# A change to a kernel

A Trainium2 kernel in raw Bass. Each change is traced through the code before it is run; then its result is given, and at the end why.

## The inputs

From the reference program:

~~~python
kernel_name = 'mk_seq_preln_d2_jaxref_r8_bd11f4'
~~~

The reference program's inputs, by name, type and shape:

~~~text
L0_attn_x: float32 [4, 256, 256]
L0_attn_Wqkv: float32 [256, 384]
L0_attn_bqkv: float32 [384]
L0_attn_Wout: float32 [256, 256]
L0_attn_bout: float32 [256]
L0_ffn_gate_w: float32 [32, 256]
L0_ffn_Wg: float32 [32, 256, 96]
L0_ffn_Wu: float32 [32, 256, 96]
L0_ffn_Wd: float32 [32, 96, 256]
L0_ffn_cWg: float32 [16, 256, 128]
L0_ffn_cWu: float32 [16, 256, 128]
L0_ffn_cWd: float32 [16, 128, 256]
L1_attn_w_in: float32 [256, 256]
L1_attn_b_in: float32 [256]
L1_attn_fm_in_w: float32 [1024, 256]
L1_attn_fm_conv_w: float32 [512, 4]
L1_attn_fm_conv_b: float32 [512]
L1_attn_fm_xproj_w: float32 [160, 512]
L1_attn_fm_dt_w: float32 [512, 128]
L1_attn_fm_dt_b: float32 [512]
L1_attn_fm_A_log: float32 [512, 16]
L1_attn_fm_D: float32 [512]
L1_attn_fm_out_w: float32 [256, 512]
L1_attn_bm_in_w: float32 [1024, 256]
L1_attn_bm_conv_w: float32 [512, 4]
L1_attn_bm_conv_b: float32 [512]
L1_attn_bm_xproj_w: float32 [160, 512]
L1_attn_bm_dt_w: float32 [512, 128]
L1_attn_bm_dt_b: float32 [512]
L1_attn_bm_A_log: float32 [512, 16]
L1_attn_bm_D: float32 [512]
L1_attn_bm_out_w: float32 [256, 512]
L1_attn_ln_g: float32 [256]
L1_attn_ln_b: float32 [256]
L1_attn_w_out: float32 [256, 256]
L1_attn_b_out: float32 [256]
L1_ffn_lut: float32 [16]
L1_ffn_gate_idx: int32 [688, 256]
L1_ffn_up_idx: int32 [688, 256]
L1_ffn_down_idx: int32 [256, 688]
~~~

## The kernel

This version passes the check below. Parts that the changes do not touch are left out, as marked.

~~~python
from contextlib import ExitStack
import numpy as np
import concourse.bass as bass
from concourse import mybir
ALU = mybir.AluOpType
ACT = mybir.ActivationFunctionType
AX = mybir.AxisListType
F32 = mybir.dt.float32
F32R = mybir.dt.float32r
U32 = mybir.dt.uint32
I32 = mybir.dt.int32
BF16 = mybir.dt.bfloat16
P = 128
D = 256
KC = D // P
NSEQ, SEQ = 4, 256
T = NSEQ * SEQ
NB = T // P
HALF = 512
NH = T // HALF
# ... lines 21 to 26 left out
NEXP, TOPK, INTER = 32, 4, 96
# ... lines 28 to 43 left out
DI, DS, DCONV, DTR = 512, 16, 4, 128
DB = DI // P
PADC = DCONV - 1
# ... lines 47 to 57 left out
class Core:
# ... lines 59 to 79 left out
    def over(self, name, shape, under, dt=F32, skip=0):
        assert skip + np.prod(shape[1:]) * 4 <= self.size[under.name] and self.size[under.name] % 32 == 0
        return self.nc.alloc_sbuf_tensor_at(name, shape, dt, offset=self.at[under.name] + skip)
# ... lines 83 to 91 left out
def constants(c, g):
    nc = c.nc
    s_set, s_const = c.sem("s_set"), c.sem("s_const")
    with nc.Block() as block:
        @block.gpsimd
        def _(e):
# ... lines 98 to 100 left out
            e.memset(g.zero[:, :], 0.0).then_inc(s_const, 1)
# ... lines 102 to 105 left out
def layernorm(c, g, name, src, feat, loads=None, beside=None, xn=None, table=None):
# ... lines 107 to 109 left out
    with ExitStack() as ctx:
# ... lines 111 to 116 left out
        with nc.Block() as block:
# ... lines 118 to 149 left out
            def _(e):
# ... lines 151 to 155 left out
                e.activation(feat[:, 0, :], ps[:, 0, :], ACT.Copy).then_inc(s_ev, 1)
# ... lines 157 to 163 left out
def attention(c, g, wt, beside):
    nc = c.nc
    sem = c.sem
    s_k, s_q, s_v, s_kh, s_kl, s_qh, s_ql, s_z, s_se, s_ma, s_pk, s_ea, s_ed, s_xb = map(
# ... lines 168 to 175 left out
    SCORES, NORMAL, TURN, VALUES, PROJECT, RESIDUAL = 1, 2, 4, 5, 6, 8
    with ExitStack() as ctx:
# ... lines 178 to 185 left out
        only = c.sb(ctx, "only", [P, 2])
# ... lines 187 to 203 left out
        PER_STEP = [range(FIRST, FIRST + 1), range(FIRST + 1, FIRST + 3), range(FIRST + 3, FIRST + 5),
# ... lines 205 to 207 left out
        bank = [t % 4 if t < FIRST + 8 else 1 for t in range(len(pieces))]
# ... lines 209 to 231 left out
        with nc.Block() as block:
# ... lines 233 to 236 left out
            def _(e):
# ... lines 238 to 241 left out
                for part in range(2):
                    for again in range(2):
                        to = selk[:, part, :, :].rearrange("p r (a s d) -> p r a s d", a=2, s=4)
                        e.tensor_copy(to[:, :, :, 2 * part + again, :], g.ident[0:KV, 0:KV].rearrange(
                            "p (r a d) -> p r a d", a=2, d=HD)).then_inc(s_se, 1)
                for part in range(2):
                    for again in range(2):
                        to = selq[:, part, :, :].rearrange("p r (a s d) -> p r a s d", a=2, s=4)
                        e.tensor_copy(to[:, :, :, 2 * again + part, :], g.ident[:, :].rearrange(
                            "p (r a d) -> p r a d", a=2, d=HD)).then_inc(s_se, 1)
                e.wait_ge(wt.at_in, wt.at_n)
                e.tensor_tensor(g.x[:, :, :], g.x[:, :, :],
                                wt.bout[:, :].unsqueeze(1).broadcast_to([P, NB, D]), ALU.add).then_inc(s_xb, 1)
# ... lines 255 to 287 left out
            def _(e):
                def copied(t):
                    e.wait_ge(s_ed if t % 2 else s_ea, t // 2 + 1)
                def rows(ps, w):
                    for h in range(NH):
                        for k in range(KC):
                            mm = e.matmul(ps[:, half(h)], w[:, k, :], g.feat[:, k, half(h)], start=k == 0,
                                          stop=k == KC - 1)
                    return mm
                def pack(t):
# ... lines 298 to 305 left out
                    elif what == "k":
# ... lines 307 to 318 left out
                rows(kvps, wt.wkv).then_inc(s_k, 1)
                for i in range(KC):
                    rows(qps[i], wt.wq[:, :, i * P:(i + 1) * P]).then_inc(s_q, 1)
# ... lines 322 to 367 left out
                def step(b, i):
                    if at := unit(b, i, SCORES):
                        scores(*at)
                    if isinstance(b, int) and b == 0:
                        for t in PER_STEP[i] if i < len(PER_STEP) else ():
                            pack(t)
                        if i == TURN or i == U - 1:
                            done = PER_STEP[TURN][0] if i == TURN else len(pieces)
                            copied(done - 1)
                            copied(done - 2)
# ... lines 378 to 443 left out
            def _(e):
                def unpack(t):
# ... lines 446 to 449 left out
                    if what == "k":
                        _, p, h = pieces[t]
                        for a in range(2):
                            i = e.activation(kk[:, p, a, half(h)], at, ACT.Copy, scale=only[:, a:a + 1])
                        i.then_inc(s_ea, 1)
                    elif what == "v":
                        e.activation(v[:, :, :], at.rearrange("p (n w) -> p n w", n=NB), ACT.Copy).then_inc(s_ea, 1)
                    else:
                        _, p, h, j = pieces[t]
                        e.activation(qs[:, p, j, half(h)], at, ACT.Copy).then_inc(s_ea, 1)
# ... lines 460 to 470 left out
                def second_copy(n, u, s):
                    if u % 2:
                        e.wait_ge(s_pt, START + n + 1)
                        e.wait_ge(s_pv, START + n - 1)
                        e.activation(pT[:, u % 2, 1, :, :], tps[:, 1, :, :], ACT.Copy).then_inc(s_pa, 1)
                def exps(n, u, s):
                    e.wait_ge(s_mx, START + n + 1)
                    e.wait_ge(s_pt, START + n - (START - 1))
                    for gg in range(GROUPS):
                        a = e.activation(prob[:, u % NP, gg, :], sps[:, u % 2, gg, :], ACT.Exp,
# ... lines 481 to 483 left out
                def heads_out(q, qb):
                    e.wait_ge(s_pv, START + (q + 1) * HJ)
                    e.wait_ge(s_op, START + q - 1)
                    e.activation(oT[:, qb, :, :].rearrange("p k t -> p (k t)"), ops[:, 0:HP * P],
                                 ACT.Copy).then_inc(s_oe, 1)
# ... lines 489 to 501 left out
def experts(c, g, dram, wt, ctx):
# ... lines 503 to 516 left out
    s_tx, s_xc, s_gu, s_si, s_wm, s_ws, s_a, s_ta, s_ac, s_d, s_yc = map(
        sem, [f"ex_{n}" for n in "tx xc gu si wm ws a ta ac d yc".split()])
# ... lines 519 to 522 left out
    lut_i = c.over("lut_i", [P, LUTW], wring, I32, skip=4 * (PSLOTS - 8) * PAIR_W)
# ... lines 524 to 528 left out
    def temporary(name, shape, dt=F32):
        nonlocal taken
        made = c.over(name, shape, wring, dt, skip=taken)
# ... lines 532 to 535 left out
    xp, me, mask, t1, t2, e1m, key = (temporary(n, [P, NB, NEXP]) for n in ("xp", "me", "mask", "t1", "t2", "e1m", "key"))
# ... lines 537 to 544 left out
    apart = c.over("apart", [P, TOPK, P], lt, skip=4 * T)
# ... lines 546 to 562 left out
    wm, ws = c.sb(ctx, "wm", [P, 2, 2, NEXP]), c.sb(ctx, "wsc", [P, 2, 2])
    a = c.over("a", [P, 2, 2, P], g.feat)
    aT = c.over("aT", [P, 2, 2, P], g.feat, skip=4 * 512)
    y = c.over("y", [P, YB, D], g.feat, skip=4 * 1024)
# ... lines 567 to 573 left out
    rows = [P, TOPK, NB // NH, D]
    g.rows_at, g.w_at = c.at[wring.name] + ROWS_SKIP, c.at[wring.name] + W_SKIP
    g.rows0 = c.over("rows_sum0", rows, wring, skip=ROWS_SKIP)
    g.wh = c.over("wh_in", [P, KC, 2 * DI], wring, F32R, skip=W_SKIP)
    g.wl = c.over("wl_in", [P, KC, 2 * DI], wring, F32R, skip=W_SKIP + 8 * KC * DI)
    win = c.over("win_raw", [P, KC, 2 * DI], wring, skip=4 * 4 * PAIR_W)
# ... lines 580 to 609 left out
    def load_rows(e, parts):
        for i in range(TILES - YB, TILES):
            e.wait_ge(s_sc[i % YB], 16 * (i // YB + 1))
        for j in parts:
            e.dma_start(g.rows0[:, j, :, :], dram["ys"][j * ROWS:j * ROWS + HALF, :]
                        .rearrange("(n p) d -> p n d", p=P)).then_inc(g.rows_in[j], 16)
    with nc.Block() as block:
# ... lines 617 to 643 left out
        def _(e):
# ... lines 645 to 647 left out
            for b in range(NB // 2):
                e.wait_ge(s_tp, b + 1)
                e.activation(g.feat[:, :, 2 * b * P:(2 * b + 2) * P], turned[b].rearrange("p (k t) -> p k t", k=KC),
                             ACT.Copy).then_inc(s_ft, 1)
            e.wait_ge(wt.late_in, wt.late_n)
            e.wait_ge(s_lt, 1)
            e.activation(lT[:, 0:HALF], ltps[:, 0, :], ACT.Copy).then_inc(s_lT, 1)
            for k in range(KC):
                e.activation(gw[:, k, :], wt.w_out[:, k, :], ACT.Identity, scale=wt.ln[:, 0, k:k + 1]).then_inc(s_gw, 1)
            e.wait_ge(s_1d, 1)
            for k in range(KC):
                e.activation(off[:, k, :], mean[:, :], ACT.Identity, scale=wt.ln[:, 1, k:k + 1]).then_inc(s_of, 1)
            e.wait_ge(s_sh, 1)
            e.activation(xp[:, :, :], xp[:, :, :], ACT.Exp).then_inc(s_ex, 1)
# ... lines 662 to 666 left out
            for i, n in enumerate(range(NB - BY_ACT, NB)):
# ... lines 668 to 672 left out
                for j in range(TOPK):
                    e.activation(place_of[:, n, j, :], apart[:, j, :], ACT.Relu, bias=1.0, scale=-1.0).then_inc(s_ap, 1)
            e.wait_ge(lut_in, 16)
            for k in range(LUTK):
                w = min((k + 1) * LCH, LUTW)
                e.activation(lut_n[:, k * LCH:w], lut_i[:, k * LCH:w], ACT.Copy).then_inc(s_lf, 1)
            def copy_x(t):
# ... lines 680 to 682 left out
                e.activation(xT[:, t % 2, :], xps[:, t % 2, 0:D], ACT.Copy).then_inc(s_xc, 1)
# ... lines 684 to 692 left out
            def copy_a(t):
# ... lines 694 to 696 left out
                e.activation(aT[:, t % 2, :, :].rearrange("p k t -> p (k t)"), aps[:, t % 2, 0:2 * P],
                             ACT.Copy).then_inc(s_ac, 1)
            def copy_y(t):
# ... lines 700 to 702 left out
                e.activation(y[:, t % YB, :], yps[:, t % 2, 0:D], ACT.Copy).then_inc(s_yc, 1)
# ... lines 704 to 716 left out
        def _(e):
# ... lines 718 to 744 left out
            e.tensor_tensor(xp[:, :, :], lg[:, :, 0:NEXP], m8[:, :, TOPK:TOPK + 1].broadcast_to([P, NB, NEXP]),
# ... lines 746 to 751 left out
            e.scalar_tensor_tensor(me[:, :, :], rest[:, :, 0:NEXP], -HIGH, xp[:, :, :], ALU.is_equal,
# ... lines 753 to 843 left out
            def chosen(t):
# ... lines 845 to 853 left out
                e.tensor_reduce(ws[:, b, :], wm[:, b, :, :], AX.X, ALU.add).then_inc(s_ws, 1)
            def hidden(t):
                b = t % 2
                if t >= NEXP:
                    e.wait_ge(s_ws, t - NEXP + 1)
                    w1, w2 = ws[:, b, 0:1], ws[:, b, 1:2]
# ... lines 860 to 1056 left out
PSTEP = 2 * DS
SSTEP = 2 * PSTEP
STEPS = NSEG * SSTEP
BROWS, CROWS = 3, 5
UPAIRS, CBUF, PBUF, DABUF, HBUF = 3, 4, 3, 3, 4
# ... lines 1062 to 1073 left out
class Side:
    def __init__(self, program):
        self.program, self.due = program, -1
    def advance(self, step):
        while self.due <= step:
            self.due = next(self.program, NEVER)
    def finish(self):
        self.advance(NEVER - 1)
# ... lines 1082 to 1099 left out
def mamba_weights(c, dram, dr, w):
# ... lines 1101 to 1106 left out
    e.dma_start(w.A[:, :, :], chunks("A_log")).then_inc(w.ready, 16)
# ... lines 1108 to 1112 left out
def dt_weights(e, dram, dr, sc):
    e.dma_start(sc.xp[:, :, :], dram[dr + "_xproj_wT"].rearrange("(k p) n -> p k n", p=P)).then_inc(sc.xp_in, 16)
    e.dma_start(sc.dtw[:, :], dram[dr + "_dt_wT"]).then_inc(sc.xp_in, 16)
def mamba(c, g, dram, wt, ws, acc, hh, hl, xn, sc, first_weights):
    nc = c.nc
    sem = lambda n: c.sem("mb_" + n)
    by_seq = lambda ap: ap.rearrange("p (b s) -> p b s", s=SEQ)
# ... lines 1120 to 1124 left out
    s_pad, s_A, s_dg, s_res, s_lh, s_ll = map(sem, "pad A dg res lh ll".split())
    s_x, s_raw, s_c, s_cv, s_z, s_zc, s_xi, s_sz = map(sem, "x raw c cv z zc xi sz".split())
    s_tap, s_cs = sem("tap"), sem("cs")
    s_nt = sem("nt")
    s_xb, s_bcc, s_bc, s_xl, s_lr, s_dm, s_ab, s_e1, s_ln, s_mx, s_dt, s_dtc, s_u = map(
# ... lines 1130 to 1132 left out
    s_da, s_ub, s_sc, s_hv, s_hp, s_av, s_ap, s_sk, s_g, s_om, s_oa = map(
        sem, "da ub sc hv hp av ap sk g om oa".split())
    xi, sz, dt, u, raw, e1 = sc.xi, sc.sz, sc.dt, sc.u, sc.raw, sc.e1
    RB, RC, uB, hS, hV, hP = sc.RB, sc.RC, sc.uB, sc.hS, sc.hV, sc.hP
    with ExitStack() as ctx:
        ya = [c.ps(ctx, f"ya{i}", [P, HALF]) for i in range(2)]
        da = [c.ps(ctx, f"da{i}", [P, HALF]) for i in range(DABUF)]
        S0, S1, S2 = (c.ps(ctx, f"side{i}", [P, HALF]) for i in range(3))
        DTB = [S1, S0, S2, S2]
        LB = [S2, S0]
        OB = [S0, S2]
        XB = [S0, S1]
        INB = [[S0, S1], [S2, da[0]]]
        TB = [ya, da[1:]]
# ... lines 1147 to 1150 left out
        GZ = [[ya[0], ya[1], da[1], da[2]], [S0, S1, S2, S0], [S2] * DB, [S2] * DB]
# ... lines 1152 to 1155 left out
        def in_rows(e, k, m, to, done):
            terms = [(wp, x, q) for q in range(KC) for wp, x in ((sc.wh, hh), (sc.wh, hl), (sc.wl, hh))]
            for i, (wp, x, q) in enumerate(terms):
                if i == 3:
                    yield
                mm = e.matmul(to[:, :], wp[:, q, m * P:(m + 1) * P], x[:, q, half_of(k)], start=i == 0,
                              stop=i == len(terms) - 1)
            mm.then_inc(done, 1)
        def x_tensor(e, k, m):
            if m:
                e.wait_ge(s_raw, DB * k + m)
            else:
                e.wait_ge(s_u, DB * (k - 1) + 2)
                e.wait_ge(s_dtc, DB * (k - 1) + 2)
                e.wait_ge(s_zc, DB * k)
            yield from in_rows(e, k, m, S0, s_x)
        def conv_tensor(e, k, m):
# ... lines 1173 to 1175 left out
            for t in range(PADC):
# ... lines 1177 to 1179 left out
                mm = e.matmul(S1[:, :], sc.dg[:, m, t, :], raw[:, m % 2, :, o:o + SEQ], start=False, stop=t == PADC - 1,
                              skip_group_check=True)
            mm.then_inc(s_c, 1)
        def project_tensor(e, k):
# ... lines 1184 to 1187 left out
            if k > 1:
                yield 2
                dt_tensor(e, k - 1, 2)
# ... lines 1191 to 1193 left out
            if k == 1:
                sum_tensor(e, 0, 2)
# ... lines 1196 to 1200 left out
            if k > 1:
                sum_tensor(e, k - 1, 2)
# ... lines 1203 to 1209 left out
            dt_tensor(e, k - 1, 3)
# ... lines 1211 to 1213 left out
            sum_tensor(e, k - 1, 3)
        def gate_tensor(e, k, dues):
            for m in range(DB):
                if k > 1:
                    e.wait_ge(s_oa, KC * (k - 1)) if m == 0 else e.wait_ge(s_zc, DB * k + m)
                elif m == 0:
                    e.wait_ge(s_raw, 2 * DB)
                elif m == 1:
                    e.wait_ge(s_cv, DB)
                elif m == 2:
                    e.wait_ge(s_u, DB)
                    e.wait_ge(s_dtc, DB)
                else:
                    e.wait_ge(s_zc, DB + 1)
                for _ in in_rows(e, k, DB + m, GZ[k][m], s_z):
                    yield dues[m] + 1
                if m < DB - 1:
                    yield dues[m + 1]
        def rows_tensor(e, k, t0):
            e.wait_ge(sc.xp_in, 32 * (k // 2 + 1))
            e.wait_ge(s_xi, DB + k)
            e.wait_ge(s_cv, DB * k)
            if k == 1:
                e.wait_ge(s_zc, DB + 2)
            for q in range(DB):
                mm = e.matmul(S1[0:2 * DS, :], sc.xp[:, q, DTR:DTR + 2 * DS], xi[:, k % 2, q, :], start=q == 0,
                              stop=q == DB - 1)
                if q == DB - 1:
                    mm.then_inc(s_xb, 1)
                yield t0 + q + 1
            e.wait_ge(s_raw, DB * (k + 1))
            if k == 1:
                e.wait_ge(s_zc, 2 * DB)
            else:
                e.wait_ge(s_oa, KC * (k - 2) + 1)
            for q in range(DB):
                mm = e.matmul(S0[:, :], sc.xp[:, q, 0:DTR], xi[:, k % 2, q, :], start=q == 0, stop=q == DB - 1)
                if q == DB - 1:
                    mm.then_inc(s_xl, 1)
                yield t0 + DB + q + 1
# ... lines 1254 to 1260 stand in the diff
                if k:
                    e.wait_ge(s_zc, DB * (k + 1))
            elif d == 3:
                e.wait_ge(s_u, DB * k + 3)
                e.wait_ge(s_dtc, DB * k + 3)
            e.matmul(DTB[d][:, :], sc.dtw[:, d * P:(d + 1) * P], sc.dtr[:, :], start=True, stop=True).then_inc(s_dm, 1)
        def sum_tensor(e, k, d):
            e.wait_ge(s_mx, DB * k + d + 1)
            e.wait_ge(s_ln, DB * k + d + 1)
            e.matmul(DTB[d][:, :], g.ident[:, :], u[:, d, :], start=False, stop=True,
                     skip_group_check=True).then_inc(s_dt, 1)
        def out_tensor(e, k, m, t0):
            w = ws[k // 2]
            if m == 0:
                e.wait_ge(s_g, DB * (k + 1))
                e.wait_ge(s_raw, DB * min(k + 3, NSEG))
                e.wait_ge(s_zc, DB * (k + 2))
            else:
                e.wait_ge(s_u, DB * (k + 2))
                e.wait_ge(s_dtc, DB * (k + 2))
            for q in range(DB):
                mm = e.matmul(OB[m][:, :], w.out[:, q, m * P:(m + 1) * P], sz[:, k % 2, q, :], start=q == 0,
                              stop=q == DB - 1)
                if q == DB - 1:
                    mm.then_inc(s_om, 1)
                yield t0 + q + 1
        def last_out_tensor(e):
            k = NSEG - 1
            w = ws[k // 2]
            yield 48
            e.wait_ge(s_g, DB * k + 2)
            e.wait_ge(s_oa, KC * k)
            for m in range(KC):
                for q in range(2):
                    e.matmul(LB[m][:, :], w.out[:, q, m * P:(m + 1) * P], sz[:, k % 2, q, :], start=q == 0, stop=False,
                             skip_group_check=True)
                    yield 49 + 2 * m + q
            yield NEVER - 1
# ... lines 1299 to 1305 left out
        def dt_tensors(e, k):
            yield 46
            dt_tensor(e, k, 0)
            yield 47
            dt_tensor(e, k, 1)
            yield 53
            sum_tensor(e, k, 0)
            yield 54
            sum_tensor(e, k, 1)
# ... lines 1315 to 1317 left out
        def side_tensor(e, seg):
            k = seg + 1
            if k == NSEG:
                yield 2
                dt_tensor(e, seg, 2)
                yield 10
                sum_tensor(e, seg, 2)
                yield 17
                dt_tensor(e, seg, 3)
# ... lines 1327 to 1329 left out
                sum_tensor(e, seg, 3)
# ... lines 1331 to 1345 left out
        def split_scalar(e, i):
# ... lines 1347 to 1349 left out
            e.activation(S2[:, :].rearrange("p (k n) -> p k n", k=KC), sc.win[:, :, p], ACT.Copy).then_inc(s_wp, 1)
            e.activation(sc.wh[:, :, p], sc.win[:, :, p], ACT.Copy).then_inc(s_wh, 1)
        def copy_x(e, k, m):
# ... lines 1353 to 1355 left out
            elif k == 1:
                e.wait_ge(s_cs, (DCONV - 1) * DB)
            e.activation(raw[:, m % 2, :, PADC:PADC + SEQ], by_seq(S0[:, :]), ACT.Copy).then_inc(s_raw, 1)
        def copy_conv(e, k, m):
# ... lines 1360 to 1362 left out
            e.activation(xi[:, k % 2, m, :], S1[:, :], ACT.Copy).then_inc(s_cv, 1)
        def newest_tap(e, k, m):
            e.wait_ge(s_raw, DB * k + m + 1)
            if m:
                e.wait_ge(s_cv, DB * (k - 1) + m)
            w = ws[k // 2]
            e.activation(by_seq(S1[:, :]), raw[:, m % 2, :, PADC:PADC + SEQ], ACT.Identity, bias=w.cvb[:, m:m + 1],
                         scale=w.cvw[:, m, PADC:DCONV]).then_inc(s_nt, 1)
        def copy_z(e, k, m):
            e.wait_ge(s_z, DB * k + m + 1)
            if m == 0 and k > 1:
                e.wait_ge(s_om, KC * (k - 1))
            e.activation(sz[:, k % 2, m, :], GZ[k][m][:, :], ACT.Copy).then_inc(s_zc, 1)
        def skip(e, pair, b):
            seg, d = pair // 2, 2 * (pair % 2) + b
            if pair:
                e.wait_ge(s_xi, DB + seg)
                e.wait_ge(s_g, 2 * pair - 1 + b)
            else:
                e.wait_ge(s_xi, b + 1)
                e.wait_ge(s_zc, b + 1)
            e.activation(ya[b][:, :], xi[:, seg % 2, d, :], ACT.Identity,
                         scale=ws[seg // 2].Dv[:, d:d + 1]).then_inc(s_sk, 1)
        def skip_scalar(e, seg):
            for i in range(2):
                for b in range(2):
                    if seg or i:
                        yield i * PSTEP + GATE_AT + b
                        skip(e, 2 * seg + i, b)
        def diagonals(e, m):
            e.wait_ge(s_c, DB)
            for t in range(PADC):
                e.activation(sc.dg[:, m, t, :], g.ident[:, :], ACT.Identity,
                             scale=ws[1].cvw[:, m, t:t + 1]).then_inc(s_dg, 1)
        def silu_x(e, k):
            e.wait_ge(s_cv, DB * k)
            e.activation(xi[:, k % 2, :, :], xi[:, k % 2, :, :], ACT.Silu).then_inc(s_xi, 1)
        def silu_z(e, k):
            e.wait_ge(s_zc, DB * (k + 1))
            e.activation(sz[:, k % 2, :, :], sz[:, k % 2, :, :], ACT.Silu).then_inc(s_sz, 1)
        def copy_rows(e, k):
# ... lines 1404 to 1410 stand in the diff
        def copy_low_rank(e, k):
# ... lines 1412 to 1418 stand in the diff
                e.wait_ge(s_bc, 16 * (k + 1))
            e.activation(e1[:, d % 2, :], DTB[d][:, :], ACT.Abs, bias=ws[k // 2].dtb[:, d:d + 1]).then_inc(s_ab, 1)
            e.activation(u[:, d, :], DTB[d][:, :], ACT.Relu, bias=ws[k // 2].dtb[:, d:d + 1]).then_inc(s_mx, 1)
        def exp(e, k, d):
            e.wait_ge(s_ab, DB * k + d + 1)
            e.activation(e1[:, d % 2, :], e1[:, d % 2, :], ACT.Exp, scale=-1.0).then_inc(s_e1, 1)
        def log(e, k, d):
            e.wait_ge(s_mx, DB * k + d + 1)
            e.wait_ge(s_e1, DB * k + d + 1)
            e.activation(DTB[d][:, :], e1[:, d % 2, :], ACT.Ln, bias=1.0).then_inc(s_ln, 1)
        def keep_dt(e, k, d):
            e.wait_ge(s_u, DB * k + d + 1)
            e.activation(dt[:, d, :], DTB[d][:, :], ACT.Copy).then_inc(s_dtc, 1)
        def silu_input(e, k):
            silu_x(e, k)
            if k == 1:
                e.wait_ge(s_zc, DB)
# ... lines 1436 to 1452 stand in the diff
            newest_tap(e, k, 0)
            yield 10
            copy_x(e, k, 1)
            yield 13
            copy_conv(e, k, 0)
            newest_tap(e, k, 1)
            yield 15
            copy_x(e, k, 2)
            yield 18
            copy_conv(e, k, 1)
            newest_tap(e, k, 2)
            yield 20
            copy_x(e, k, 3)
            yield 23
            copy_conv(e, k, 2)
            newest_tap(e, k, 3)
            yield 24
            parts(e, k - 1, 3)
            yield 25
            exp(e, k - 1, 3)
            yield 26
            log(e, k - 1, 3)
            yield 28
            copy_conv(e, k, 3)
            yield 31
            keep_dt(e, k - 1, 3)
            yield 33
            silu_input(e, k)
        def first_block_scalar(e):
            yield 3
            parts(e, 0, 2)
            yield 4
            exp(e, 0, 2)
            yield 5
            log(e, 0, 2)
            yield 11
            keep_dt(e, 0, 2)
        def first_gate_scalar(e):
            for due, m in ((31, 0), (35, 1), (39, 2), (41, 3)):
# ... lines 1492 to 1495 left out
        def first_rows_scalar(e):
# ... lines 1497 to 1510 left out
            copy_low_rank(e, 1)
# ... lines 1512 to 1514 left out
            parts(e, 1, 0)
            yield 53
            exp(e, 1, 0)
            parts(e, 1, 1)
            yield 54
            exp(e, 1, 1)
            split_scalar(e, 1)
            yield 55
            log(e, 1, 0)
            yield 56
            log(e, 1, 1)
# ... lines 1526 to 1528 left out
            keep_dt(e, 1, 0)
            yield 62
            keep_dt(e, 1, 1)
            split_scalar(e, 3)
        def begin_scalar(e, seg):
# ... lines 1534 to 1540 left out
            parts(e, seg, 2)
            yield 11
            exp(e, seg, 2)
            yield 12
            log(e, seg, 2)
            yield 20
            keep_dt(e, seg, 2)
        def middle_scalar(e, seg):
# ... lines 1549 to 1559 left out
            copy_low_rank(e, k)
# ... lines 1561 to 1563 left out
            parts(e, k, 0)
            yield 53
            exp(e, k, 0)
            parts(e, k, 1)
            yield 54
            exp(e, k, 1)
            yield 55
            log(e, k, 0)
            yield 56
            log(e, k, 1)
# ... lines 1574 to 1578 left out
            keep_dt(e, k, 0)
            yield 62
            keep_dt(e, k, 1)
        def last_scalar(e):
            yield from begin_scalar(e, NSEG - 1)
            yield 23
            parts(e, NSEG - 1, 3)
            yield 24
            exp(e, NSEG - 1, 3)
            yield 25
            log(e, NSEG - 1, 3)
            yield 31
            keep_dt(e, NSEG - 1, 3)
            yield from table_scalar(e)
        def table_scalar(e):
            for i, p in enumerate(LPARTS):
                yield 34 + 2 * i
                e.activation(sc.lh[:, p], g.lutw[:, p], ACT.Copy).then_inc(s_lh, 1)
# ... lines 1597 to 1613 left out
        def input_vector(e, k, d):
            e.wait_ge(s_dt, DB * k + d + 1)
            e.tensor_tensor(u[:, d, :], DTB[d][:, :], xi[:, k % 2, d, :], ALU.mult).then_inc(s_u, 1)
# ... lines 1617 to 1648 left out
        with nc.Block() as block:
            @block.sync
            def _(e):
                for j in range(TOPK):
                    e.dma_start(sc.parts[1][:, j, :, :], dram["ys"][j * ROWS + HALF:j * ROWS + T, :]
                                .rearrange("(n p) d -> p n d", p=P)).then_inc(s_ys[TOPK + j], 16)
                first_weights()
                mamba_weights(c, dram, "bm", ws[1])
                rows = STEPS // 2
                row = lambda r, at: dram["bc"][at + r % DS:at + r % DS + 1, half_of(r // (SSTEP // 2))].broadcast_to([P, HALF])
                for i in range(rows + BEHIND):
                    if i < rows:
# ... lines 1661 to 1666 left out
                    if r >= 0:
# ... lines 1668 to 1670 left out
                        e.dma_start(RC[:, r % CROWS, :], row(r, DS)).then_inc(s_rc[r % CROWS], 16)
            @block.gpsimd
            def _(e):
                e.memset(raw[:, :, :, 0:PADC], 0.0).then_inc(s_pad, 1)
                e.memset(raw[:, :, :, PADC + SEQ:], 0.0).then_inc(s_pad, 1)
                e.memset(sc.zero[:, :], 0.0).then_inc(s_pad, 1)
# ... lines 1677 to 1680 left out
                for r in range((STEPS + LATE) // 2):
                    if 2 * r < STEPS:
                        seg, pair, d = place(2 * r)[:3]
                        if r % DS == 0:
                            e.wait_ge(s_u, DB * seg + d + 2) if r else e.wait_ge(s_u, 1)
# ... lines 1686 to 1688 left out
                        if r == 0:
                            e.tensor_tensor(uB[:, 0, 0, :], u[:, 0, :], RB[:, 0, :], ALU.mult).then_inc(s_uf, 1)
                            e.wait_ge(s_u, 2)
                            e.tensor_tensor(uB[:, 0, 1, :], u[:, 1, :], RB[:, 0, :], ALU.mult).then_inc(s_ub, 1)
                            continue
# ... lines 1694 to 1706 left out
            def _(e):
# ... lines 1708 to 1711 left out
                def features(h):
                    for k in range(KC):
                        e.wait_ge(s_tp, KC * h + k + 1)
                        e.activation(g.feat[:, k, half_of(h)], TB[h][k][:, :], ACT.Copy).then_inc(s_ft, 1)
                def gelu(h, m):
                    hs = half_of(h)
                    e.wait_ge(s_in, KC * h + m + 1)
                    e.activation(acc[:, m, hs], INB[h][m][:, :], ACT.Gelu, bias=wt.b_in[:, m:m + 1]).then_inc(s_h, 1)
                    e.wait_ge(s_h, KC * h + m + 1)
                    e.activation(hh[:, m, hs], acc[:, m, hs], ACT.Copy).then_inc(s_hh, 1)
                root(0)
                e.preload_act_table_set("gelu_and_others")
                features(0)
                gelu(0, 0)
                gelu(0, 1)
                e.preload_act_table_set("sqrt_and_others")
                root(1)
                e.preload_act_table_set("gelu_and_others")
                e.wait_ge(s_pad, 3)
                e.wait_ge(ws[0].ready, ws[0].count)
                def take(m):
                    e.wait_ge(s_x, m + 1)
                    if m >= 2:
                        e.wait_ge(s_cs, (DCONV - 1) * (m - 1))
                    e.activation(raw[:, m % 2, :, PADC:PADC + SEQ], by_seq(XB[m % 2][:, :]), ACT.Copy).then_inc(s_raw, 1)
                    e.activation(xi[:, 0, m, :], XB[m % 2][:, :], ACT.Identity, bias=ws[0].cvb[:, m:m + 1],
                                 scale=ws[0].cvw[:, m, PADC:DCONV]).then_inc(s_tap, 1)
                def silu(m):
                    e.wait_ge(s_cs, (DCONV - 1) * (m + 1))
                    e.activation(xi[:, 0, m, :], xi[:, 0, m, :], ACT.Silu).then_inc(s_xi, 1)
                def silu_gate(m):
                    e.wait_ge(s_z, m + 1)
                    e.activation(sz[:, 0, m, :], GZ[0][m][:, :], ACT.Silu).then_inc(s_zc, 1)
                take(0)
                take(1)
                features(1)
                gelu(1, 0)
                take(2)
                gelu(1, 1)
                take(3)
                e.preload_act_table_set("silu_and_others")
                silu(0)
                silu(1)
                silu(2)
# ... lines 1756 to 1764 stand in the diff
                    e.wait_ge(s_A, 2 * i + 1)
                    e.activation(w.A[:, :, :], w.A[:, :, :], ACT.Copy, scale=-1.0).then_inc(s_A, 1)
                first_dt_scalar(e)
                side = None
                for n in range(STEPS):
                    seg, pair, d, b, r = place(n)
                    if n % SSTEP == 0:
# ... lines 1772 to 1778 stand in the diff
                        if on_pool(n - DABUF):
                            e.wait_ge(s_sc, n - DABUF + 1)
                        else:
                            e.wait_ge(s_hv, vector_steps(n - DABUF + 1))
                    to, first = by_seq(da[n % DABUF][:, :]), 0 if seg < 2 else SEQ - 1
                    rest = slice(1, SEQ) if seg < 2 else slice(0, SEQ - 1)
                    stays = n >= DABUF and on_pool(n - DABUF) and place(n - DABUF)[0] // 2 == seg // 2
                    if not stays:
# ... lines 1787 to 1794 stand in the diff
            def _(e):
                def product(n):
                    k, r = vector_steps(n), place(n)[4]
                    e.wait_ge(s_rc[r % CROWS], 16 * (r // CROWS + 1))
                    if k >= CBUF:
                        e.wait_ge(s_av, k - CBUF + 1)
                    e.wait_ge(s_sc, n + 1)
                    e.tensor_tensor(hV[:, k % CBUF, :], da[n % DABUF][:, :], RC[:, r % CROWS, :],
                                    ALU.mult).then_inc(s_hv, 1)
                def gate(pair, b):
                    last, seg, d = (pair + 1) * PSTEP, pair // 2, 2 * (pair % 2) + b
                    e.wait_ge(s_av, vector_steps(last - 1 + b))
                    e.wait_ge(s_ap, pool_steps(last))
                    e.wait_ge(s_sz, seg) if seg else e.wait_ge(s_s0, 1) if pair else e.wait_ge(s_zc, 2)
                    e.tensor_tensor(sz[:, seg % 2, d, :], ya[b][:, :], sz[:, seg % 2, d, :], ALU.mult).then_inc(s_g, 1)
                def sums(h):
                    at = slice(h * HB, (h + 1) * HB)
                    for j in range(TOPK):
                        e.wait_ge(s_ys[h * TOPK + j], 16)
                        if j:
                            e.wait_ge(s_yx[h], j)
                        e.tensor_tensor(g.x[:, at, :], g.x[:, at, :], sc.parts[h][:, j, :, :], ALU.add).then_inc(s_yx[h], 1)
                    e.wait_ge(s_yx[h], TOPK)
                def statistics(h):
                    for n in range(h * HB, (h + 1) * HB):
                        e.bn_stats(g.stats[:, n, :], g.x[:, n, :]).then_inc(s_st, 1)
                    e.wait_ge(s_st, (h + 1) * HB)
                    for n in range(h * HB, (h + 1) * HB):
                        e.bn_aggr(mv[:, n, :], g.stats[:, n, :]).then_inc(s_ag, 1)
                    b = slice(h * HB, (h + 1) * HB)
                    e.wait_ge(s_ag, (h + 1) * HB)
                    e.tensor_scalar(sm[:, 0, b], mv[:, b, 1], EPS, None, ALU.add).then_inc(s_va, 1)
                def normal(h):
                    var, sd, r, q = (sm[:, i, h * HB:(h + 1) * HB] for i in range(4))
                    e.wait_ge(s_sd, h + 1)
                    e.reciprocal(r, sd).then_inc(s_in1, 1)
                    e.wait_ge(s_in1, 5 * h + 1)
                    e.tensor_tensor(q, r, r, ALU.mult).then_inc(s_in1, 1)
                    e.wait_ge(s_in1, 5 * h + 2)
# ... lines 1834 to 1854 left out
                e.wait_ge(ws[0].ready, ws[0].count)
                for m in range(DB):
                    e.wait_ge(s_raw, m + 1)
                    e.wait_ge(s_tap, m + 1)
                    to = by_seq(xi[:, 0, m, :])
                    for t in range(PADC):
                        e.wait_ge(s_cs, PADC * m + t)
                        e.scalar_tensor_tensor(to, raw[:, m % 2, :, t:t + SEQ], ws[0].cvw[:, m, t:t + 1], to, ALU.mult,
                                               ALU.add).then_inc(s_cs, 1)
                for m in range(DB):
                    for t in range(PADC):
                        e.tensor_scalar(sc.dg[:, m, t, :], g.ident[:, :], ws[0].cvw[:, m, t:t + 1], None,
# ... lines 1867 to 1870 left out
                side = None
                for n in range(STEPS):
                    seg, pair, d, b, r = place(n)
                    if n % SSTEP == 0:
                        if side:
                            side.finish()
                        side = Side(side_vector(e, seg))
# ... lines 1878 to 1880 left out
                    e.wait_ge(s_da, 2 * n + 2)
                    e.wait_ge(s_ub, r + 1) if n else e.wait_ge(s_uf, 1)
                    way = slice(None) if seg < 2 else slice(None, None, -1)
                    a = da[n % DABUF]
                    if on_pool(n):
                        k = pool_steps(n)
                        if k >= HBUF:
                            e.wait_ge(s_hp, k - HBUF + 1)
                        e.tensor_tensor_scan(hS[:, k % HBUF, way], a[:, way], uB[:, r % UPAIRS, b, way], 0.0,
                                             ALU.mult, ALU.add).then_inc(s_sc, 1)
                    else:
                        e.tensor_tensor_scan(a[:, way], a[:, way], uB[:, r % UPAIRS, b, way], 0.0,
                                             ALU.mult, ALU.add).then_inc(s_sc, 1)
                    if n and not on_pool(n - 1):
                        product(n - 1)
                    side.advance(n % SSTEP)
                side.finish()
                product(STEPS - 1)
                for i in range(3):
                    table_vector(e, i)
                gate(STEPS // PSTEP - 1, 0)
                gate(STEPS // PSTEP - 1, 1)
                for i in range(3, len(LPARTS)):
                    table_vector(e, i)
                for m in range(KC):
                    out_vector(e, NSEG - 1, m)
            @block.tensor
            def _(e):
                def add(n, at, done):
                    return e.matmul(ya[n % 2][:, :], g.ident[:, :], at, start=False, stop=False,
                                    skip_group_check=True).then_inc(done, 1)
                def turn(h):
                    for k in range(KC):
                        for n in range(HB):
                            b = h * HB + n
                            e.wait_ge(s_xn, b + 1)
                            mm = e.transpose(TB[h][k][:, n * P:(n + 1) * P], xn[:, b, k * P:(k + 1) * P], g.ident[:, :])
                        mm.then_inc(s_tp, 1)
                def inputs(h, m):
                    for k in range(KC):
                        e.wait_ge(s_ft, KC * h + k + 1)
                        mm = e.matmul(INB[h][m][:, :], wt.w_in[:, k, m * P:(m + 1) * P], g.feat[:, k, half_of(h)],
                                      start=k == 0, stop=k == KC - 1)
                    mm.then_inc(s_in, 1)
# ... lines 1925 to 1937 stand in the diff
                e.wait_ge(s_wl, XPARTS)
                e.wait_ge(s_hl, KC)
                for m in range(DB):
                    if m == 2:
                        turn(1)
                    if m >= 2:
                        inputs(1, m - 2)
                        e.wait_ge(s_tap, m - 1)
                    else:
                        e.wait_ge(s_h, m + 1)
                    whole(in_rows(e, 0, m, XB[m % 2], s_x))
                e.wait_ge(s_wl, len(WPARTS))
                for m in range(2):
# ... lines 1951 to 1965 stand in the diff
                        side = Side(side_tensor(e, seg))
                    side.advance(pair % 2 * PSTEP + AHEAD)
                    begun = 0
                    for i, n in enumerate(summed(pair)):
                        if n % 2 == begun and begun < 2:
                            e.wait_ge(s_sk, 2 * pair + begun + 1)
                            begun += 1
                        if on_pool(n):
                            k = pool_steps(n)
                            e.wait_ge(s_hp, k + 1)
                            add(n, hP[:, k % PBUF, :], s_ap)
                        else:
                            k = vector_steps(n)
                            e.wait_ge(s_hv, k + 1)
                            add(n, hV[:, k % CBUF, :], s_av)
                        side.advance(pair % 2 * PSTEP + i + AHEAD)
                    if pair % 2:
                        side.finish()
def finish(c, g, out, wt, acc, lh, ll):
    nc = c.nc
    sem = lambda n: c.sem("fo_" + n)
    s_t, s_z, s_bs, s_ag, s_va, s_ln, s_r, s_nw, s_x, s_xn, s_tp, s_hi, s_lo = map(
        sem, "t z bs ag va ln r nw x xn tp hi lo".split())
    s_g, s_u, s_si, s_a, s_ah, s_al, s_y, s_xo, s_o = map(sem, "g u si a ah al y xo o".split())
    M, HB = len(FB), NB // NH
    tables = [(h, m) for h in range(NH) for m in range(M)]
    def views(w):
        bounds = np.cumsum([0, KC * FM, KC * FM, KC * BW, M * D])
        return [w[:, a:b].rearrange("p (k n) -> p k n", k=n) for a, b, n in zip(bounds, bounds[1:], (KC, KC, KC, M))]
    with ExitStack() as ctx:
        (gh, uh, bh, dh), (gl, ul, bl, dl) = views(lh), views(ll)
        xh, xl = (c.sb(ctx, n, [P, KC, T], F32R) for n in ("ff_xh", "ff_xl"))
        xn = c.sb(ctx, "ff_xn", [P, NB, D])
        st, mv = c.sb(ctx, "fo_st", [P, 2, NB, 6]), c.sb(ctx, "fo_mv", [P, 2, NB, 2])
        va, ri, qq = (c.sb(ctx, n, [P, 2, NB]) for n in ("fo_va", "fo_ri", "fo_qq"))
        si, a = c.sb(ctx, "ff_si", [P, 2, HALF]), c.sb(ctx, "ff_a", [P, 2, HALF])
        ah, al = (c.sb(ctx, n, [P, M, T], F32R) for n in ("ff_ah", "ff_al"))
        pt = [c.ps(ctx, f"fo_t{h}", [P, HB, D]) for h in range(NH)]
        pz = [c.ps(ctx, f"fo_z{h}", [P, HB, D]) for h in range(NH)]
# ... lines 2005 to 2010 left out
        with nc.Block() as block:
            @block.tensor
            def _(e):
# ... lines 2014 to 2020 left out
                def gates(i):
# ... lines 2022 to 2034 left out
                    for j, (wh, wl, sem) in enumerate(((gh, gl, s_g), (uh, ul, s_u))):
# ... lines 2036 to 2077 left out
            def _(e):
                def variance(l, h, count, done):
# ... lines 2080 to 2082 left out
                    e.wait_ge(s_ag, done * HB)
# ... lines 2084 to 2116 left out
                def act(i):
# ... lines 2118 to 2124 left out
                    else:
                        e.wait_ge(s_u, i + 1 - h)
# ... lines 2127 to 2167 left out
            def _(e):
                def inverse(l, h, count):
# ... lines 2170 to 2173 left out
                    e.activation(r, r, ACT.Exp, scale=-0.5).then_inc(s_r, 1)
                def high_x(h):
                    for k in range(KC):
                        e.wait_ge(s_tp, h * KC + k + 1)
                        e.activation(xh[:, k, half_of(h)], turned[h][:, k, :], ACT.Copy).then_inc(s_hi, 1)
# ... lines 2179 to 2185 left out
                def high(i):
# ... lines 2187 to 2189 left out
                    e.activation(ah[0:r, m, half_of(h)], a[0:r, i % 2, :], ACT.Copy).then_inc(s_ah, 1)
# ... lines 2191 to 2214 left out
def build(nc, dram, out):
    with ExitStack() as ctx:
# ... lines 2217 to 2224 left out
        g.zero = c.sb(ctx, "zero_rows", [P, XROW])
        dram["xs"] = nc.dram_tensor("x_rows", (ROWS, XROW), F32, kind="Internal").ap()
        dram["ys"] = nc.dram_tensor("y_rows", (TOPK * ROWS, D), F32, kind="Internal").ap()
        dram["bc"] = nc.dram_tensor("bc_rows", (2 * DS, T), F32, kind="Internal").ap()
# ... lines 2229 to 2256 left out
        def later_loads():
# ... lines 2258 to 2267 left out
            e.dma_start(dram["xs"][T:ROWS, :], g.zero[:, :]).then_inc(wt.zero_in, 16)
# ... lines 2269 to 2278 left out
        lh, ll = (c.over(n, [P, LUTW], place_of_table, F32R, skip=4 * i * LUTW) for i, n in enumerate(("lut_h", "lut_l")))
        with ExitStack() as mm:
            wf, wb, sc = Shared(), Shared(), Shared()
            for w, dr in ((wf, "fm"), (wb, "bm")):
                w.A, w.Dv = c.sb(mm, dr + "_A", [P, DB, DS]), c.sb(mm, dr + "_Dv", [P, DB])
# ... lines 2284 to 2287 left out
            def in_place(name, shape, dt=F32):
                nonlocal at
                at += 4 * int(np.prod(shape[1:]))
                return c.over(name, shape, place_of_table, dt, skip=at - 4 * int(np.prod(shape[1:])))
# ... lines 2292 to 2294 left out
            sc.xp, sc.dtw = in_place("wxp", [P, DB, DTR + 2 * DS]), in_place("wdt", [P, DI])
# ... lines 2296 to 2299 left out
            sc.xi, sc.sz = (c.sb(mm, n, [P, 2, DB, HALF]) for n in ("xi", "sz"))
# ... lines 2301 to 2304 left out
            parts = [P, TOPK, NB // NH, D]
            assert c.at[sc.hS.name] == c.at[sc.hV.name] + c.size[sc.hV.name] + c.size[sc.hP.name]
            assert g.rows_at == c.at[sc.sz.name]
            sc.parts = [g.rows0,
                        nc.alloc_sbuf_tensor_at("rows_sum1", parts, F32, offset=c.at[sc.hV.name])]
            sc.zero = c.sb(mm, "zero", [P, NHS])
            sc.dtr, sc.e1 = c.over("dtr", [P, HALF], g.feat), c.over("e1", [P, 2, HALF], g.feat, skip=8 * HALF)
            sc.bcr = c.over("bcr", [2 * DS, HALF], g.feat, skip=12 * HALF)
# ... lines 2313 to 2372 left out
~~~

## The check

Each version is built for the chip and then run in the instruction-level simulator with its race detector on. The run must end, and the outputs must be finite and agree with the reference within bounds. A version can fail by a data race, a semaphore race, a deadlock, NaN or inf, wrong values, a read of memory that it has not written, or a refusal by the build. The simulator fills memory that was never written with NaN and refuses most reads of bytes that still belong to an earlier tile.

## Change 1, to the kernel above

~~~diff
--- before.py
+++ after.py
@@ -1254,7 +1254,11 @@
         def dt_tensor(e, k, d):
             if d == 0:
                 e.wait_ge(s_lr, k + 1)
-                e.wait_ge(s_bcc, k + 1)
+                if k:
+                    e.wait_ge(s_bcc, k + 1)
+            elif d == 1:
+                if k == 0:
+                    e.wait_ge(s_bcc, 1)
             elif d == 2:
                 if k == 1:
                     e.wait_ge(s_wl, 2 * len(WPARTS))
@@ -1404,7 +1408,7 @@
             e.wait_ge(s_xb, k + 1)
             if k:
                 e.wait_ge(s_ln, DB * k)
-            e.activation(sc.bcr[:, :], S1[0:2 * DS, :], ACT.Copy).then_inc(s_bcc, 1)
+            e.activation(sc.bcr[:, :], (S1 if k else S0)[0:2 * DS, :], ACT.Copy).then_inc(s_bcc, 1)
         def send_rows(e, k):
             e.wait_ge(s_bcc, k + 1)
             e.dma_start(dram["bc"][:, half_of(k)], sc.bcr[:, :]).then_inc(s_bc, 16)
@@ -1412,7 +1416,7 @@
             e.wait_ge(s_xl, k + 1)
             if k:
                 e.wait_ge(s_dm, DB * k)
-            e.activation(sc.dtr[:, :], S0[:, :], ACT.Copy).then_inc(s_lr, 1)
+            e.activation(sc.dtr[:, :], (S0 if k else S1)[:, :], ACT.Copy).then_inc(s_lr, 1)
         def parts(e, k, d):
             e.wait_ge(s_dm, DB * k + d + 1)
             if d == 1:
@@ -1436,17 +1440,23 @@
                 e.activation(sz[:, 0, 2:DB, :], sz[:, 0, 2:DB, :], ACT.Silu).then_inc(s_s0, 1)
             e.preload_act_table_set("natural_log_exp_and_others")
         def first_dt_scalar(e):
+            parts(e, 0, 0)
+            exp(e, 0, 0)
+            log(e, 0, 0)
             copy_rows(e, 0)
             send_rows(e, 0)
-            copy_low_rank(e, 0)
-            for d in range(2):
-                parts(e, 0, d)
-                exp(e, 0, d)
-            for d in range(2):
-                log(e, 0, d)
+            e.wait_ge(s_A, 4)
+            e.wait_ge(s_dt, 1)
+            e.activation(by_seq(da[0][:, :])[:, :, 0], sc.zero[:, :], ACT.Copy).then_inc(s_da, 1)
+            e.activation(by_seq(da[0][:, :])[:, :, 1:], by_seq(DTB[0][:, :])[:, :, 1:], ACT.Exp,
+                         scale=ws[0].A[:, 0, 0:1]).then_inc(s_da, 1)
+            keep_dt(e, 0, 0)
+            parts(e, 0, 1)
+            exp(e, 0, 1)
+            log(e, 0, 1)
             for m in range(2, DB):
                 copy_z(e, 0, m)
-            keep_dt(e, 0, 0)
+            keep_dt(e, 0, 1)
         def project_scalar(e, k):
             yield 7
             copy_x(e, k, 0)
@@ -1756,9 +1766,8 @@
                 silu(3)
                 silu_gate(0)
                 silu_gate(1)
-                skip(e, 0, 0)
-                skip(e, 0, 1)
                 e.preload_act_table_set("natural_log_exp_and_others")
+                copy_low_rank(e, 0)
                 for i, w in enumerate(ws):
                     e.wait_ge(w.ready, w.count)
                     e.activation(w.A[:, :, :], w.A[:, :, :], ACT.Exp).then_inc(s_A, 1)
@@ -1772,7 +1781,9 @@
                         if side:
                             side.finish()
                         side = Side(side_scalar(e, seg))
-                        e.wait_ge(s_A, 4)
+                    if n == 0:
+                        side.advance(0)
+                        continue
                     if n % PSTEP < 2:
                         e.wait_ge(s_dtc, DB * seg + d + 1)
                     if n >= DABUF:
@@ -1787,8 +1798,9 @@
                         e.activation(to[:, :, first], sc.zero[:, :], ACT.Copy).then_inc(s_da, 1)
                     e.activation(to[:, :, rest], by_seq(dt[:, d, :])[:, :, rest], ACT.Exp,
                                  scale=ws[seg // 2].A[:, d, r % DS:r % DS + 1]).then_inc(s_da, 2 if stays else 1)
-                    if n == 0:
-                        keep_dt(e, 0, 1)
+                    if n == 1:
+                        skip(e, 0, 0)
+                        skip(e, 0, 1)
                     side.advance(n % SSTEP)
                 side.finish()
             @block.vector
@@ -1925,13 +1937,16 @@
                 def whole(program):
                     for _ in program:
                         pass
+                def low_rank():
+                    for q in range(DB):
+                        e.wait_ge(s_xi, q + 1)
+                        mm = e.matmul(S1[:, :], sc.xp[:, q, 0:DTR], xi[:, 0, q, :], start=q == 0, stop=q == DB - 1)
+                    mm.then_inc(s_xl, 1)
                 def rows(q):
-                    e.wait_ge(s_xi, q + 1)
-                    for to, w, done in ((S1[0:2 * DS, :], sc.xp[:, q, DTR:DTR + 2 * DS], s_xb),
-                                        (S0[:, :], sc.xp[:, q, 0:DTR], s_xl)):
-                        mm = e.matmul(to, w, xi[:, 0, q, :], start=q == 0, stop=q == DB - 1)
-                        if q == DB - 1:
-                            mm.then_inc(done, 1)
+                    mm = e.matmul(S0[0:2 * DS, :], sc.xp[:, q, DTR:DTR + 2 * DS], xi[:, 0, q, :], start=q == 0,
+                                  stop=q == DB - 1)
+                    if q == DB - 1:
+                        mm.then_inc(s_xb, 1)
                 turn(0)
                 inputs(0, 0)
                 inputs(0, 1)
@@ -1951,15 +1966,18 @@
                     whole(in_rows(e, 0, DB + m, GZ[0][m], s_z))
                 e.wait_ge(sc.xp_in, 32)
                 e.wait_ge(s_tap, DB)
-                for m in range(DB):
+                low_rank()
+                rows(0)
+                dt_tensor(e, 0, 0)
+                for m in range(1, DB):
                     rows(m)
+                sum_tensor(e, 0, 0)
+                dt_tensor(e, 0, 1)
                 e.wait_ge(s_h, KC * NH)
-                for d in range(DB - 1):
-                    dt_tensor(e, 0, d)
                 for m in range(2, DB):
                     whole(in_rows(e, 0, DB + m, GZ[0][m], s_z))
-                for d in range(2):
-                    sum_tensor(e, 0, d)
+                sum_tensor(e, 0, 1)
+                dt_tensor(e, 0, 2)
                 for pair in range(STEPS // PSTEP):
                     seg = pair // 2
                     if pair % 2 == 0:
~~~

### Trace

1. The hunks in order.
 - `dt_tensor`: for k=0 the `s_bcc` wait moves from d=0 to d=1.
 - `copy_rows`: for k=0 it reads S0[0:32] instead of S1.
 - `copy_low_rank`: for k=0 it reads S1 instead of S0.
 - `first_dt_scalar`: reordered. d=0 is finished first, and step 0's `da[0]` is built from `DTB[0]` (S1) after `s_A` 4 and `s_dt` 1. `keep_dt(e, 0, 1)` moves here.
 - Scalar prologue: both pair-0 skips leave, and `copy_low_rank(e, 0)` comes before the A exponentials.
 - Step loop: `s_A` wait removed, and n=0 does only `side.advance(0)`. The skips follow n=1.
 - Tensor: `low_rank()` goes into S1 and `rows` into S0. The dt and sum calls for d=0 and d=1 are interleaved with these, and dt d=2 comes last.

2. Are S0 and S1 free when the new matmuls start? Their earlier content is the x rows in `XB = [S0, S1]`, read by `take`. The tensor queue passes `e.wait_ge(s_tap, DB)` first, and each `s_tap` follows the `raw` copy from the same bank on Scalar. `low_rank` waits for `s_xi` 1..4, so `rows` needs no wait of its own. Closed.

3. Bank contents, traced.
 - `low_rank` fills S1 and raises `s_xl` to 1. Scalar copies S1 to `dtr` and raises `s_lr` to 1.
 - `rows(0)` writes S0[0:32]. `dt_tensor(e, 0, 0)` waits for `s_lr` 1 and then overwrites S1, so the copy out is over.
 - `rows(1..3)` finish S0 and raise `s_xb` to 1. `copy_rows` reads S0 and raises `s_bcc` to 1. `dt_tensor(e, 0, 1)` waits for that before it writes S0 with start=True.
 - The open group in S0 is not touched by start=True in S1, because the Trainium skill's PSUM page limits the clear to the bank and quadrants written.

 The swapped banks agree.

4. Does the shared feature space break? `dtr` takes bytes 0..2047 of `g.feat`, `e1` takes 4096..8191 and `bcr` takes 6144..8191, so `bcr` equals `e1[:, 1]`. `parts(e, 0, 0)` uses only `e1[:, 0]`. `parts` at d=1 waits for `s_bc` 16, which follows the DMA that reads `bcr`. The projection matmuls that read `feat` ended before `gelu(1, 1)` passed its `s_in` wait. Closed.

5. Is there a cycle?
 - Scalar's `parts(e,0,0)` needs `s_dm` 1, which needs `s_lr` 1, already given. `log` gives `s_ln` 1. `copy_rows` needs `s_xb` 1, given by `rows(3)`, which Tensor issues before waiting for anything else.
 - `sum_tensor(e,0,0)` needs `s_mx` 1 and `s_ln` 1, then gives `s_dt` 1.
 - `dt_tensor(e,0,1)` needs `s_bcc` 1 and gives `s_dm` 2. Scalar's `parts(e,0,1)` through `log` give `s_ln` 2.
 - `copy_z` for 2 and 3 needs `s_z` 3 and 4, issued before `sum_tensor(e,0,1)`.
 - `keep_dt(e,0,1)` needs `s_u` 2, from Vector after `s_dt` 2.

 No cycle appears in these waits.

6. S2 and the da banks: `da[0]` is `INB[1][1]`, and `gelu(1, 1)` waits for its own `s_h` 4 before Scalar goes on. The `da[0]` write is therefore after that read, and Tensor's write was before it. Tensor passes `s_h` 4 before z goes into `da[1]` and `da[2]`, and before dt d=2 goes into S2. Closed.

7. `s_da` counts: step 0 now gives two increments, for the first column and for the rest. Vector waits for `2 * n + 2` = 2. Step 1 adds two, giving 4, and step 2 gives 6. At n=3, `stays` gives 2 at once or 1+1, as before. The scan's `da[0]` is complete: columns 0 of both sequences come from `sc.zero` (memset behind `s_pad` 3), and the others from Exp. `place(0)` gives d=0, r=0, matching `A[:, 0, 0:1]`. At n=1 the loop waits for `s_dtc` 2, which both `keep_dt` calls have given.

8. Skips after n=1: `ya[0]` and `ya[1]` were read by `silu_gate` on Scalar. `skip` waits for `s_zc` 1 and 2, and Tensor's first add waits for `s_sk` 1. Vector's `gate` waits for `s_av`, which needs the adds. `first_block_scalar` has its first due at 3, so `side.advance(0)` adds nothing visible that depends on the skips. Closed.

9. Who else uses S1 when the new Exp reads it? The new lines are `e.wait_ge(s_dt, 1)` and then an activation whose input is `by_seq(DTB[0][:, :])[:, :, 1:]`, that is S1. Vector has `input_vector`: `e.wait_ge(s_dt, DB * k + d + 1)`, then `tensor_tensor(u[:, d, :], DTB[d][:, :], ...)` with `s_u`. For k=0, d=0 it too waits for `s_dt` 1 and then reads S1. Both readers are released by one increment. Is either ordered behind the other?

10. Scalar side: between `s_dt` 1 and the Exp there is only the two-element zero write into `da[0]`. The `s_u` wait comes later, inside `keep_dt(e, 0, 0)`. Vector side: the call for d=0 is in lines left out. It cannot wait for step 0's `s_da`, though: before the change that increment came after `keep_dt(e,0,0)`, which waits for `s_u` 1, so such a wait would have been a cycle in the passing version. Those Vector lines are unchanged. Nothing printed orders Vector's S1 read against Scalar's new S1 read.

11. Do two reads matter? The bytes are only read, so there is no ordinary data hazard. The Trainium skill's PSUM page, however, says that two engines on one bank and quadrant at once raise a collision, with ScalarE-read against VectorE-read included, and that the readers mostly get wrong data. Both operands cover all 128 partitions of S1. `keep_dt` is written for this: it reads the same bank and stores to `dt`, has no data need of `u`, and still begins with `e.wait_ge(s_u, DB * k + d + 1)`. The new Exp goes round that guard.

12. Do they meet in time? Vector's read covers 512 fp32 columns, several hundred ns. Scalar's Exp begins after one tiny activation and covers 510 columns. With Vector idle at `s_dt` 1 they overlap. If Vector is still in the twelve diagonal multiplies they may be apart in time, but no semaphore guarantees it.

13. Later writers of S1: the Exp precedes `keep_dt(e,0,0)` on Scalar's FIFO queue, so its read is covered by `s_dtc`. No second fault arises there. Bank swap, counts and deadlock all close. The remaining fault is the unordered pair of S1 accesses by Scalar and Vector, a PSUM bank conflict. The doubt is whether the check's detector counts two reads; the guard in `keep_dt` suggests that it does. The forecast is a data race of the bank kind.

Verdict before the run: it fails with a data race (chance of passing: 32 in 100).

### Result

The version failed with a data race.

~~~text
PsumBankConflict: PSUM bank conflict (core 0): Activation READ(side1) and the earlier DVE READ(side1) both use PSUM bank 6, partitions 0-31, and nothing orders them: the earlier instruction is DVE instruction #694 and engine Activation is only synchronized with DVE instructions through #679.
Prior Instruction I-8346 : DVE TensorTensor wait:S[mb_dt]>=1 out=[dt.float32@u_set:[[2048, 128], [1, 512]]] in=[dt.float32@side1_set:[[512, 128], [1, 512]], dt.float32@xi_set:[[4096, 128], [1, 512]]] op=AluOpType.mult  update:S[mb_u]++1
Current Instruction I-7118 : ACT Activation out=[dt.float32@da0_set+1:[[512, 128], [256, 2], [1, 255]]] in=[dt.float32@side1_set+1:[[512, 128], [256, 2], [1, 255]], 0, dt.float32@fm_A_set:[[64, 128], [1, 1]], 0] func=ActivationFunctionType.Exp  update:S[mb_da]++1
~~~

## Trying a fix

Steps 9 to 12 found this: the message's `side1` is S1, in bank 6. DVE #694, waiting for `mb_dt` 1 and raising `mb_u`, is `input_vector` for d=0; the Activation is the new Exp. Scalar has observed DVE only through #679, so the Exp needs the `s_u` 1 wait that `keep_dt` has.

~~~diff
--- before.py
+++ after.py
@@ -1447,5 +1447,5 @@
             send_rows(e, 0)
             e.wait_ge(s_A, 4)
-            e.wait_ge(s_dt, 1)
+            e.wait_ge(s_u, 1)
             e.activation(by_seq(da[0][:, :])[:, :, 0], sc.zero[:, :], ACT.Copy).then_inc(s_da, 1)
             e.activation(by_seq(da[0][:, :])[:, :, 1:], by_seq(DTB[0][:, :])[:, :, 1:], ACT.Exp,
~~~

`s_u` 1 comes after Vector's S1 read, which itself waited for `s_dt` 1, so the sum is still covered. No new cycle arises: the original Scalar program waited for `s_u` 1 before step 0's `s_da`, and Tensor's sum for d=0 needs nothing later from Scalar. Counts stay the same and step 0 is still built straight from S1 before `keep_dt`. The remaining risk is a second fault hidden by the first, for instance around the moved skips or left-out Vector lines. Chance of passing: 85 in 100.

The patched version passed the check.

The run confirms that the added order removes the conflict and that the wait closes no cycle in the simulator; the patched version was not run on a chip. The patch cures the fault. It gives up the overlap of the two S1 reads, and holds the small zero write into `da[0]` as well, which does not read S1. Step 0 is still built before `keep_dt`. The change's other hunks passed only together, so none is proven alone.

## Why change 1 failed

The rule comes from the message and from the Trainium skill's PSUM page: two engines on one bank and quadrant at once collide, two reads included, which raises an error and mostly gives the readers wrong data. Before the change, Scalar's own read of S1 for this step was in `keep_dt`, behind its `s_u` wait. A chip would be harmed whenever the two reads overlap in time; how often they do was not run.

The trace in hindsight. Steps 9 to 11 decided it, and they hold. The recount holds as well: `bcr` and `e1[:, 1]` share bytes 6144 to 8191, the Exp covers 2 × 255 = 510 columns, and `s_da` reaches 2 and then 4. Step 10 rested on left-out Vector lines, but its cycle argument covers them. Step 13's doubt whether two reads count is settled: they do. Step 12's estimate of the timing was not tested; the message reports missing order. The pass of the patched version agrees with the trace's findings on counts and deadlock in the simulator.

To carry over. When a change adds a second engine's direct read of a PSUM bank, check that the two reads are ordered, either one behind the other's completion, and not only both behind the producer: two reads of one bank and quadrant can also collide.
